# A change to a kernel

A Trainium2 kernel in raw Bass. Each change is traced through the code before it is run; then its result is given, and at the end why.

## The inputs

From the reference program:

~~~python
kernel_name = 'mk_dlrm_tower_d1_rec_r8_8725f2'
~~~

The reference program's inputs, by name, type and shape:

~~~text
dense_ctx: float32 [1024, 16]
ids: int32 [1024, 32]
tbl_0: float32 [1250, 16]
tbl_1: float32 [1000, 16]
tbl_2: float32 [1000, 16]
tbl_3: float32 [1000, 16]
tbl_4: float32 [125000, 16]
tbl_5: float32 [1250, 16]
tbl_6: float32 [12500, 16]
tbl_7: float32 [1000, 16]
tbl_8: float32 [1000, 16]
tbl_9: float32 [12500, 16]
tbl_10: float32 [1000, 16]
tbl_11: float32 [12500, 16]
tbl_12: float32 [12500, 16]
tbl_13: float32 [12500, 16]
tbl_14: float32 [1000, 16]
tbl_15: float32 [1250, 16]
tbl_16: float32 [1000, 16]
tbl_17: float32 [125000, 16]
tbl_18: float32 [1250, 16]
tbl_19: float32 [1000, 16]
tbl_20: float32 [12500, 16]
tbl_21: float32 [12500, 16]
tbl_22: float32 [12500, 16]
tbl_23: float32 [1250, 16]
tbl_24: float32 [125000, 16]
tbl_25: float32 [1000, 16]
tbl_26: float32 [125000, 16]
tbl_27: float32 [1000, 16]
tbl_28: float32 [12500, 16]
tbl_29: float32 [125000, 16]
tbl_30: float32 [1250, 16]
tbl_31: float32 [1000, 16]
W_top1: float32 [208, 512]
b_top1: float32 [512]
W_top2: float32 [512, 256]
b_top2: float32 [256]
W_top3: float32 [256, 1]
L0_rec_W0: float32 [32, 32, 64]
L0_rec_W1: float32 [32, 64, 64]
L0_rec_W2: float32 [32, 64, 64]
~~~

## The kernel

This version passes the check below.

~~~python
from contextlib import ExitStack
import numpy as np
import concourse.bass as bass
from concourse import mybir
F32 = mybir.dt.float32
I32 = mybir.dt.int32
U32 = mybir.dt.uint32
ALU = mybir.AluOpType
ACT = mybir.ActivationFunctionType
AX_X = mybir.AxisListType.X
P = 128
FIELDS = 32
DIM = 16
BATCH = 1024
MAPS = 64
SAMPLES = 64
COLS = SAMPLES * DIM
HALF = 512
SH = SAMPLES // 2
STREAMS = BATCH // SAMPLES
TB = 2 * SAMPLES
TILES = BATCH // TB
GROUPS = P // FIELDS
GATHERS = SAMPLES // GROUPS
ROWS = 2 * FIELDS
NCH = FIELDS * MAPS // P
BASES = [1, 5, 9, 13, 0, 2, 3, 4, 6, 7, 8, 10, 11, 12, 14, 15]
L0CH = 4
H1, H2 = 512, 256
DENSE = 16
ZD_ROWS = MAPS + DENSE
Y_ROW = 96
ZD_BUFS = 3
ZG_BUFS = 4
DMA_RING = 8192
ORDER = [(0, 0), (0, 1), (1, 0), (0, 2), (1, 1)]
for _t in range(1, TILES):
    ORDER += [(2 * _t, 0), (2 * _t - 1, 2), (2 * _t, 1), (2 * _t + 1, 0), (2 * _t, 2), (2 * _t + 1, 1)]
ORDER += [(STREAMS - 1, 2)]
HEAD = 5
POOL_CHUNKS = {(0, 0): 0, (1, 0): 0, (0, 1): 4, (1, 1): 4, (0, 2): 2, (1, 2): 2}
POOL_CHUNKS_FIRST = {(0, 0): 0, (1, 0): 0, (0, 1): 2, (1, 1): 4, (0, 2): 2, (1, 2): 2}
SUMS_AFTER = [5, 5, 4]
GATHERS_FIRST = 24
GATHERS_EARLY = 8
GATHERS_AFTER = {(1, 2): [2, 3], (0, 1): [2, 2, 2, 4], (0, 2): [2, 2], (1, 1): [3, 3, 2, 5]}
GATHERS_AFTER_FIRST = {(1, 2): [2, 3], (0, 1): [2, 6], (0, 2): [2, 2], (1, 1): [3, 3, 2, 5]}
class Plan:
    def __init__(self):
        self.dve, self.pool, self.merged = [], [], []
        nd = ng = 0
        for stream, layer in ORDER:
            n = L0CH if layer == 0 else NCH
            split = n - (POOL_CHUNKS if stream > 1 else POOL_CHUNKS_FIRST)[stream % 2, layer]
            dve = [("dve", nd + i, j, min(2, split - j)) for i, j in enumerate(range(0, split, 2))]
            pool = [("pool", ng + i, j, 1) for i, j in enumerate(range(split, n))]
            merged, taken = [], 0
            for i, item in enumerate(dve):
                merged.append(item)
                while taken < len(pool) and (taken + 1) * len(dve) <= (i + 1) * (len(pool) + 1):
                    merged.append(pool[taken])
                    taken += 1
            self.dve.append(dve)
            self.pool.append(pool)
            self.merged.append(merged + pool[taken:])
            nd += len(dve)
            ng += len(pool)
PLAN = Plan()
def phase_of(stream, layer):
    return ORDER.index((stream, layer))
def before_in_slot(q):
    same = [x for x in range(q) if ORDER[x][0] % 2 == ORDER[q][0] % 2]
    return same[-1] if same else None
def sums_at():
    items = [(q, x) for q in range(len(ORDER)) for x in range(len(PLAN.dve[q]))]
    at = []
    for q, (_, layer) in enumerate(ORDER):
        i = items.index((q, len(PLAN.dve[q]) - 1)) + SUMS_AFTER[layer]
        at.append(items[i] if i < len(items) else None)
    return at
def evacuations(q):
    return sum(layer < 2 for _, layer in ORDER[:q + 1])
def build_cin_tower(nc, ids, dense_t, tables, w0a, w0b, w12, wtop1, btop1, wtop2, btop2, wtop3, eye, out):
    with ExitStack() as ctx:
        def sb(name, shape, dt=F32):
            return ctx.enter_context(nc.sbuf_tensor(name, shape, dt))
        def psum(name, shape):
            return ctx.enter_context(nc.psum_tensor(name, shape, F32))
        def sem(name):
            return ctx.enter_context(nc.semaphore(name))
        rolled = sb("rolled", [P, 2, NCH, COLS])
        zd = sb("zd", [P, ZD_BUFS, 2, COLS])
        zg = sb("zg", [P, ZG_BUFS, COLS])
        xk_sb = sb("xk_sb", [P, 2, COLS])
        base = sb("base", [P, COLS])
        relu_ab = sb("relu_ab", [P, 2, HALF])
        emb = sb("emb", [P, 2, GATHERS * DIM])
        ids_sb = sb("ids_sb", [P, 1 + STREAMS * GATHERS], I32)
        index = sb("index", [P, STREAMS * GATHERS], I32)
        w0 = sb("w0", [P, L0CH + 1, MAPS])
        w12_sb = sb("w12_sb", [P, 2, NCH, MAPS])
        wt1a = sb("wt1a", [P, H1])
        wt1b = sb("wt1b", [ZD_ROWS, H1])
        wt2 = sb("wt2", [P, H1 // P, H2])
        wt3 = sb("wt3", [P, H2 // P])
        bt1 = sb("bt1", [P, H1 // P])
        bt2 = sb("bt2", [P, H2 // P])
        eye_sb = sb("eye_sb", [P, P])
        zpart = sb("zpart", [P, 2, 3, 2, SH])
        z01 = sb("z01", [P, TB])
        z2d_y = sb("z2d_y", [P, BATCH])
        h1 = sb("h1", [P, H1 // P, TB])
        h2 = sb("h2", [P, H2 // P, TB])
        z2d, y_sb = z2d_y[0:ZD_ROWS, :], z2d_y[Y_ROW:Y_ROW + 1, :]
        w0rev = zg[:, 0, 0:L0CH * MAPS].rearrange("p (j k) -> p j k", k=MAPS)
        acc = psum("acc", [P, 2, HALF])
        xk_ps = psum("xk_ps", [P, 2, COLS])
        stage = psum("stage", [P, HALF])
        mlp = psum("mlp", [P, HALF])
        scratch = nc.dram_tensor("x0_scratch", [STREAMS, ROWS, COLS], F32, kind="Internal").ap()
        first_ids_in = sem("first_ids_in")
        later_ids_in = sem("later_ids_in")
        first_index = sem("first_index")
        later_index = sem("later_index")
        w0_in = sem("w0_in")
        w0_ready = sem("w0_ready")
        const_in = sem("const_in")
        const_count = 16 * 10
        gathered = [sem("gathered_a"), sem("gathered_b")]
        scratch_in = [sem("scratch_a_in"), sem("scratch_b_in")]
        base_in = sem("base_in")
        rolled_in = [[sem(f"rolled_{'ab'[s]}{j}_in") for j in range(NCH)] for s in range(2)]
        base_ps = sem("base_ps")
        squares_ready = sem("squares_ready")
        zd_ready = sem("zd_ready")
        zd_used = sem("zd_used")
        zg_ready = sem("zg_ready")
        zg_used = sem("zg_used")
        xk_ps_ready = sem("xk_ps_ready")
        xk_sb_ready = sem("xk_sb_ready")
        relu_ready = sem("relu_ready")
        reduced = sem("reduced")
        zsum_done = sem("zsum_done")
        zsum_sb = sem("zsum_sb")
        h1_done = sem("h1_done")
        h1_sb = sem("h1_sb")
        h2_done = sem("h2_done")
        h2_sb = sem("h2_sb")
        y_done = sem("y_done")
        y_ready = sem("y_ready")
        last_z01_done = sem("last_z01_done")
        last_z01_sb = sem("last_z01_sb")
        last_z2_done = sem("last_z2_done")
        last_z2_sb = sem("last_z2_sb")
        last_h1_done = sem("last_h1_done")
        last_h1_sb = sem("last_h1_sb")
        last_h2_done = sem("last_h2_done")
        last_h2_sb = sem("last_h2_sb")
        out_done = sem("out_done")
        block = ctx.enter_context(nc.Block())
        def repeated(x, w):
            return bass.AP(x.tensor, x.offset, [x.ap[0], [0, w], x.ap[-1]])
        def by_half(x):
            return x.rearrange("p (s h b) -> p s h b", s=2, h=2)
        last_h1_bank = [xk_ps[:, 0, 0:TB], xk_ps[:, 0, HALF:HALF + TB], stage[:, 0:TB], acc[:, 0, 0:TB]]
        last_h2_bank = [mlp[:, 0:TB], acc[:, 1, 0:TB]]
        last_y_bank = xk_ps[0:1, 0, 0:TB]
        @block.sync
        def _(sp):
            def store_scratch(i):
                sp.wait_ge(gathered[i % 2], 16 * GATHERS * (i // 2 + 1))
                for copy in range(2):
                    sp.dma_start(scratch[i, copy * FIELDS:(copy + 1) * FIELDS, :].rearrange(
                        "f (g c) -> (f g) c", g=GROUPS), emb[:, i % 2, :]).then_inc(scratch_in[i % 2], 16)
            def rows_from(first, i, step):
                return bass.AP(scratch.tensor, scratch.offset + (i * ROWS + first) * COLS,
                               [[COLS, FIELDS], [step * COLS, GROUPS], [1, COLS]])
            def load_stream(i):
                s = i % 2
                sp.wait_ge(scratch_in[s], 32 * (i // 2 + 1))
                if i > 0:
                    sp.wait_ge(base_ps, 2 * i)
                    sp.wait_ge(squares_ready, i)
                sp.dma_start(base[:, :], rows_from(0, i, 0)).then_inc(base_in, 16)
                order = PLAN.merged[phase_of(i - 2, 2) if i > 1 else phase_of(i, 1)]
                for who, n, first, w in order:
                    if i > 1:
                        sp.wait_ge(zd_ready if who == "dve" else zg_ready, n + 1)
                    for j in range(first, first + w):
                        sp.dma_start(rolled[:, s, j, :], rows_from(BASES[j], i, 1)).then_inc(rolled_in[s][j], 16)
            sp.dma_start(ids_sb[:, 0:1 + GATHERS], ids[:, 0:1 + GATHERS]).then_inc(first_ids_in, 16)
            sp.dma_start(ids_sb[:, 1 + GATHERS:], ids[:, 1 + GATHERS:]).then_inc(later_ids_in, 16)
            sp.dma_start(w0[:, :, :], w0a).then_inc(w0_in, 16)
            sp.dma_start(w0rev, w0b).then_inc(w0_in, 16)
            sp.dma_start(w12_sb[:, 0, :, :], w12[0]).then_inc(const_in, 16)
            sp.dma_start(w12_sb[:, 1, :, :], w12[1]).then_inc(const_in, 16)
            sp.dma_start(eye_sb[:, :], eye).then_inc(const_in, 16)
            sp.dma_start(wt1a[:, :], wtop1[0:P, :]).then_inc(const_in, 16)
            sp.dma_start(wt1b[:, :], wtop1[P:P + ZD_ROWS, :]).then_inc(const_in, 16)
            sp.dma_start(wt2[:, :, :], wtop2.rearrange("(c p) n -> p c n", p=P)).then_inc(const_in, 16)
            sp.dma_start(wt3[:, :], wtop3).then_inc(const_in, 16)
            sp.dma_start(bt1[:, :], btop1).then_inc(const_in, 16)
            sp.dma_start(bt2[:, :], btop2).then_inc(const_in, 16)
            sp.dma_start(z2d[MAPS:ZD_ROWS, :], dense_t).then_inc(const_in, 16)
            for i in range(STREAMS):
                store_scratch(i)
                load_stream(i)
            sp.wait_ge(y_ready, TILES)
            sp.dma_start(out.rearrange("b o -> o b"), y_sb[:, :]).then_inc(out_done, 16)
            sp.wait_ge(out_done, 16)
        @block.gpsimd
        def _(pool):
            def gather(g):
                i, c = g // GATHERS, g % GATHERS
                if c == 0:
                    if i == 1:
                        pool.wait_ge(later_index, 1)
                    if i > 1:
                        pool.wait_ge(scratch_in[i % 2], 32 * (i // 2))
                pool.indirect_dma_start(emb[:, i % 2, c * DIM:(c + 1) * DIM], None, tables,
                                        bass.IndirectOffsetOnAxis(index[:, g:g + 1].bitcast(U32), 0)
                                        ).then_inc(gathered[i % 2], 16)
            def product(q, n, j):
                stream, layer = ORDER[q]
                s = stream % 2
                if n >= ZG_BUFS:
                    pool.wait_ge(zg_used, n - ZG_BUFS + 1)
                if layer == 1:
                    pool.wait_ge(rolled_in[s][j], 16 * (stream // 2 + 1))
                nc.gpsimd.tensor_tensor(zg[:, n % ZG_BUFS, :], rolled[:, s, j, :], xk_sb[:, s, :],
                                        ALU.mult).then_inc(zg_ready, 1)
            total = STREAMS * GATHERS
            pool.wait_ge(first_index, 1)
            done = 0
            def gathers(n):
                nonlocal done
                for g in range(done, min(total, done + n)):
                    gather(g)
                    done = g + 1
            gathers(GATHERS_FIRST)
            pool.wait_ge(zd_ready, len(PLAN.dve[0]))
            gathers(GATHERS_EARLY)
            for q, (stream, layer) in enumerate(ORDER):
                if PLAN.pool[q]:
                    pool.wait_ge(xk_sb_ready, 4 * evacuations(before_in_slot(q)))
                for x, (_, n, j, _) in enumerate(PLAN.pool[q]):
                    product(q, n, j)
                    gathers((GATHERS_AFTER if stream > 1 else GATHERS_AFTER_FIRST)[stream % 2, layer][x])
        @block.vector
        def _(dve):
            dve.wait_ge(first_ids_in, 16)
            nc.vector.tensor_tensor(index[:, 0:GATHERS], ids_sb[:, 1:1 + GATHERS],
                                    ids_sb[:, 0:1].to_broadcast([P, GATHERS]), ALU.add).then_inc(first_index, 1)
            dve.wait_ge(later_ids_in, 16)
            nc.vector.tensor_tensor(index[:, GATHERS:], ids_sb[:, 1 + GATHERS:],
                                    ids_sb[:, 0:1].to_broadcast([P, (STREAMS - 1) * GATHERS]),
                                    ALU.add).then_inc(later_index, 1)
            dve.wait_ge(w0_in, 32)
            nc.vector.tensor_tensor(w0[:, 0:L0CH, :], w0[:, 0:L0CH, :], w0rev,
                                    ALU.add).then_inc(w0_ready, 1)
            def reduce_d(q):
                stream, layer = ORDER[q]
                s, t = stream % 2, stream // 2
                if layer == 0 and s == 0 and t > 1:
                    dve.wait_ge(zsum_done, t - 1)
                dve.wait_ge(relu_ready, q + 1)
                nc.vector.tensor_reduce(zpart[:, t % 2, layer, s, :],
                                        relu_ab[:, s, :].rearrange("p (b d) -> p b d", d=DIM),
                                        AX_X, ALU.add).then_inc(reduced, 1)
            sums = sums_at()
            for q, (stream, layer) in enumerate(ORDER):
                s = stream % 2
                if layer == 0:
                    dve.wait_ge(base_ps, 2 * (stream + 1))
                else:
                    dve.wait_ge(xk_ps_ready, 4 * evacuations(before_in_slot(q)))
                for x, (_, n, j, w) in enumerate(PLAN.dve[q]):
                    if n >= ZD_BUFS:
                        dve.wait_ge(zd_used, n - ZD_BUFS + 1)
                    for c in range(j, j + w):
                        if layer == 0 or (layer == 1 and c >= L0CH):
                            dve.wait_ge(rolled_in[s][c], 16 * (stream // 2 + 1))
                    nc.vector.tensor_tensor(zd[:, n % ZD_BUFS, 0:w, :], rolled[:, s, j:j + w, :],
                                            repeated(xk_ps[:, s, :], w), ALU.mult).then_inc(zd_ready, 1)
                    for r in range(q):
                        if sums[r] == (q, x):
                            reduce_d(r)
            for r in range(len(ORDER)):
                if sums[r] is None:
                    reduce_d(r)
        @block.scalar
        def _(act):
            def base_to_ps(i):
                s = i % 2
                act.wait_ge(base_in, 16 * (i + 1))
                for h in range(2):
                    nc.scalar.copy(xk_ps[:, s, h * HALF:(h + 1) * HALF],
                                   base[:, h * HALF:(h + 1) * HALF]).then_inc(base_ps, 1)
                nc.scalar.activation(xk_sb[:, s, :], base[:, :], ACT.Square).then_inc(squares_ready, 1)
            def evacuate(q):
                stream, layer = ORDER[q]
                s = stream % 2
                who, n, _, _ = PLAN.merged[q][-1]
                act.wait_ge(zd_used if who == "dve" else zg_used, n + 1)
                if layer < 2:
                    for dst, ready in ((xk_ps, xk_ps_ready), (xk_sb, xk_sb_ready)):
                        for h in range(2):
                            for copy in range(2):
                                nc.scalar.activation(
                                    dst[copy * MAPS:(copy + 1) * MAPS, s, h * HALF:(h + 1) * HALF],
                                    acc[h * MAPS:(h + 1) * MAPS, s, :], ACT.Relu).then_inc(ready, 1)
                before = before_in_slot(q)
                if before is not None:
                    act.wait_ge(reduced, before + 1)
                nc.scalar.activation(relu_ab[:, s, :], acc[:, s, :], ACT.Relu).then_inc(relu_ready, 1)
            def zsum_to_sb(m):
                act.wait_ge(zsum_done, m + 1)
                nc.scalar.copy(z01[:, :], mlp[:, 0:TB]).then_inc(zsum_sb, 1)
                nc.scalar.copy(z2d[0:MAPS, m * TB:(m + 1) * TB], mlp[0:MAPS, TB:2 * TB]).then_inc(zsum_sb, 1)
            def h1_to_sb(m):
                act.wait_ge(h1_done, m + 1)
                for c in range(H1 // P):
                    nc.scalar.activation(h1[:, c, :], mlp[:, c * TB:(c + 1) * TB], ACT.Relu,
                                         bias=bt1[:, c:c + 1]).then_inc(h1_sb, 1)
            def h2_to_sb(m):
                act.wait_ge(h2_done, m + 1)
                for c in range(H2 // P):
                    nc.scalar.activation(h2[:, c, :], mlp[:, c * TB:(c + 1) * TB], ACT.Relu,
                                         bias=bt2[:, c:c + 1]).then_inc(h2_sb, 1)
            def y_to_sb(m):
                act.wait_ge(y_done, m + 1)
                nc.scalar.copy(y_sb[:, m * TB:(m + 1) * TB], mlp[0:1, 0:TB]).then_inc(y_ready, 1)
            base_to_ps(0)
            evacuate(0)
            base_to_ps(1)
            for q in range(1, len(ORDER)):
                stream, layer = ORDER[q]
                k = (q - HEAD) % 6 if q >= HEAD else None
                m = (q - HEAD) // 6
                if q == HEAD:
                    act.wait_ge(const_in, const_count)
                if k == 4:
                    h1_to_sb(m)
                if k == 5:
                    h2_to_sb(m)
                    y_to_sb(m)
                evacuate(q)
                if k == 2:
                    zsum_to_sb(m)
                if layer == 2 and stream + 2 < STREAMS:
                    base_to_ps(stream + 2)
            act.wait_ge(last_z01_done, 1)
            nc.scalar.copy(z01[:, :], stage[:, 0:TB]).then_inc(last_z01_sb, 1)
            m = TILES - 1
            act.wait_ge(last_z2_done, 1)
            nc.scalar.copy(z2d[0:MAPS, m * TB:], mlp[0:MAPS, TB:2 * TB]).then_inc(last_z2_sb, 1)
            for c in range(H1 // P):
                act.wait_ge(last_h1_done, c + 1)
                nc.scalar.activation(h1[:, c, :], last_h1_bank[c], ACT.Relu, bias=bt1[:, c:c + 1]
                                     ).then_inc(last_h1_sb, 1)
            for c in range(H2 // P):
                act.wait_ge(last_h2_done, c + 1)
                nc.scalar.activation(h2[:, c, :], last_h2_bank[c], ACT.Relu, bias=bt2[:, c:c + 1]
                                     ).then_inc(last_h2_sb, 1)
            act.wait_ge(y_done, TILES)
            nc.scalar.copy(y_sb[:, m * TB:], last_y_bank).then_inc(y_ready, 1)
        @block.tensor
        def _(pe):
            def phase(q, **between):
                stream, layer = ORDER[q]
                s = stream % 2
                merged = PLAN.merged[q]
                before = before_in_slot(q)
                if before is not None:
                    pe.wait_ge(relu_ready, before + 1)
                for i, (who, n, j, w) in enumerate(merged):
                    pe.wait_ge(zd_ready if who == "dve" else zg_ready, n + 1)
                    for c in range(w):
                        weights = w0[:, j + c, :] if layer == 0 else w12_sb[:, layer - 1, j + c, :]
                        z = zd[:, n % ZD_BUFS, c, :] if who == "dve" else zg[:, n % ZG_BUFS, :]
                        for h in range(2):
                            end = nc.tensor.matmul(acc[h * MAPS:(h + 1) * MAPS, s, :], weights,
                                                   z[:, h * HALF:(h + 1) * HALF],
                                                   start=(i == 0 and c == 0),
                                                   stop=(i == len(merged) - 1 and c == w - 1))
                    end.then_inc(zd_used if who == "dve" else zg_used, 1)
                    if layer == 0 and i == 0:
                        pe.wait_ge(squares_ready, stream + 1)
                        for h in range(2):
                            nc.tensor.matmul(acc[h * MAPS:(h + 1) * MAPS, s, :], w0[:, L0CH, :],
                                             xk_sb[:, s, h * HALF:(h + 1) * HALF], start=False, stop=False)
                    if "early" in between and i == 0:
                        between["early"]()
                    if "late" in between and i == len(merged) * 2 // 3:
                        between["late"]()
            def half_sums(m, dst, layer):
                for h in range(2):
                    end = nc.tensor.matmul(by_half(dst)[:, :, h, :], eye_sb[:, h * MAPS:(h + 1) * MAPS],
                                           zpart[:, m % 2, layer, :, :], start=True, stop=True)
                return end
            def zsum(m):
                pe.wait_ge(reduced, phase_of(2 * m + 1, 2) + 1)
                if m > 0:
                    pe.wait_ge(y_ready, m)
                half_sums(m, mlp[0:MAPS, 0:TB], 0)
                half_sums(m, mlp[MAPS:P, 0:TB], 1)
                half_sums(m, mlp[0:MAPS, TB:2 * TB], 2).then_inc(zsum_done, 1)
            def mlp1(m):
                pe.wait_ge(zsum_sb, 2 * (m + 1))
                for c in range(H1 // P):
                    dst = mlp[:, c * TB:(c + 1) * TB]
                    nc.tensor.matmul(dst, wt1a[:, c * P:(c + 1) * P], z01[:, :], start=True, stop=False)
                    end = nc.tensor.matmul(dst, wt1b[:, c * P:(c + 1) * P], z2d[:, m * TB:(m + 1) * TB],
                                           start=False, stop=True)
                end.then_inc(h1_done, 1)
            def mlp2(m):
                pe.wait_ge(h1_sb, 4 * (m + 1))
                for c in range(H2 // P):
                    for k in range(H1 // P):
                        end = nc.tensor.matmul(mlp[:, c * TB:(c + 1) * TB], wt2[:, k, c * P:(c + 1) * P],
                                               h1[:, k, :], start=(k == 0), stop=(k == H1 // P - 1))
                end.then_inc(h2_done, 1)
            def mlp3(m):
                pe.wait_ge(h2_sb, 2 * (m + 1))
                for k in range(H2 // P):
                    end = nc.tensor.matmul(mlp[0:1, 0:TB], wt3[:, k:k + 1], h2[:, k, :],
                                           start=(k == 0), stop=(k == H2 // P - 1))
                end.then_inc(y_done, 1)
            pe.wait_ge(w0_ready, 1)
            pe.wait_ge(const_in, const_count)
            def last_sums():
                pe.wait_ge(reduced, phase_of(STREAMS - 1, 1) + 1)
                half_sums(TILES - 1, stage[0:MAPS, 0:TB], 0)
                half_sums(TILES - 1, stage[MAPS:P, 0:TB], 1).then_inc(last_z01_done, 1)
            for q in range(HEAD):
                phase(q)
            for m in range(TILES - 1):
                q = HEAD + 6 * m
                phase(q)
                phase(q + 1)
                phase(q + 2)
                zsum(m)
                phase(q + 3)
                phase(q + 4, late=lambda: mlp1(m))
                phase(q + 5, early=lambda: mlp2(m), late=lambda: mlp3(m))
            phase(len(ORDER) - 1, late=last_sums)
            m = TILES - 1
            pe.wait_ge(last_z01_sb, 1)
            pe.wait_ge(relu_ready, len(ORDER) - 1)
            for c in range(H1 // P):
                nc.tensor.matmul(last_h1_bank[c], wt1a[:, c * P:(c + 1) * P], z01[:, :], start=True, stop=False)
            pe.wait_ge(y_ready, m)
            pe.wait_ge(reduced, len(ORDER))
            half_sums(m, mlp[0:MAPS, TB:2 * TB], 2).then_inc(last_z2_done, 1)
            pe.wait_ge(last_z2_sb, 1)
            for c in range(H1 // P):
                nc.tensor.matmul(last_h1_bank[c], wt1b[:, c * P:(c + 1) * P], z2d[:, m * TB:],
                                 start=False, stop=True).then_inc(last_h1_done, 1)
            for k in range(H1 // P):
                pe.wait_ge(last_h1_sb, k + 1)
                for c in range(H2 // P):
                    end = nc.tensor.matmul(last_h2_bank[c], wt2[:, k, c * P:(c + 1) * P], h1[:, k, :],
                                           start=(k == 0), stop=(k == H1 // P - 1))
                    if k == H1 // P - 1:
                        end.then_inc(last_h2_done, 1)
            for k in range(H2 // P):
                pe.wait_ge(last_h2_sb, k + 1)
                end = nc.tensor.matmul(last_y_bank, wt3[:, k:k + 1], h2[:, k, :],
                                       start=(k == 0), stop=(k == H2 // P - 1))
            end.then_inc(y_done, 1)
def layout(inputs):
    p = np.arange(P)
    base = np.array(BASES)
    m = (base[:, None] + p[None, :] % 4 + p[None, :] // 4) % FIELDS
    h = np.broadcast_to(p % MAPS, m.shape)
    w12 = np.stack([np.asarray(inputs[f"L0_rec_W{n}"])[m, h].transpose(1, 0, 2) for n in (1, 2)])
    W0 = np.asarray(inputs["L0_rec_W0"])
    h0 = np.broadcast_to(p // 4, m.shape)
    w0a = np.zeros((P, L0CH + 1, MAPS), np.float32)
    w0a[:, 0:L0CH] = W0[m, h0].transpose(1, 0, 2)[:, 0:L0CH]
    w0a[0:P:4, L0CH] = W0[np.arange(FIELDS), np.arange(FIELDS)]
    w0b = np.array(W0[h0, m].transpose(1, 0, 2)[:, 0:L0CH])
    w0b[3:P:4, L0CH - 1] = 0.0
    tables = [np.asarray(inputs[f"tbl_{f}"]) for f in range(FIELDS)]
    first = np.concatenate([[0], np.cumsum([len(x) for x in tables])[:-1]]).astype(np.int32)
    ids = np.asarray(inputs["ids"]).reshape(STREAMS, GROUPS, GATHERS, FIELDS).transpose(3, 1, 0, 2)
    ids = np.concatenate([np.repeat(first, GROUPS)[:, None], ids.reshape(P, STREAMS * GATHERS)], axis=1)
    return {
        "ids": ids.astype(np.int32),
        "dense_t": np.asarray(inputs["dense_ctx"]).T,
        "tables": np.concatenate(tables),
        "w0a": w0a, "w0b": w0b, "w12": w12,
        "wtop1": np.asarray(inputs["W_top1"]), "btop1": np.asarray(inputs["b_top1"]).reshape(-1, P).T,
        "wtop2": np.asarray(inputs["W_top2"]), "btop2": np.asarray(inputs["b_top2"]).reshape(-1, P).T,
        "wtop3": np.asarray(inputs["W_top3"]).reshape(-1, P).T,
        "eye": np.eye(P, dtype=np.float32),
    }
def kernel(**inputs):
    from concourse import bacc
    from concourse.bass_utils import run_bass_kernel_spmd
    arrays = {f"{k}_in": np.ascontiguousarray(v) for k, v in layout(inputs).items()}
    nc = bacc.Bacc("TRN2", target_bir_lowering=False, num_devices=1,
                   dynamic_dma_scratch_size=DMA_RING)
    aps = {k[:-3]: nc.dram_tensor(k, v.shape, mybir.dt.from_np(v.dtype), kind="ExternalInput").ap()
           for k, v in arrays.items()}
    out = nc.dram_tensor("y_out", (BATCH, 1), F32, kind="ExternalOutput").ap()
    build_cin_tower(nc, out=out, **aps)
    r = run_bass_kernel_spmd(nc, [arrays], core_ids=[0])
    return r.results[0]["y_out"]
~~~

## The check

Each version is built for the chip and then run in the instruction-level simulator with its race detector on. The run must end, and the outputs must be finite and agree with the reference within bounds. A version can fail by a data race, a semaphore race, a deadlock, NaN or inf, wrong values, a read of memory that it has not written, or a refusal by the build. The simulator fills memory that was never written with NaN and refuses most reads of bytes that still belong to an earlier tile.

## Change 1, to the kernel above

~~~diff
--- before.py
+++ after.py
@@ -33,7 +33,7 @@
 ZD_BUFS = 3
 ZG_BUFS = 4
 DMA_RING = 8192
-ORDER = [(0, 0), (0, 1), (1, 0), (0, 2), (1, 1)]
+ORDER = [(0, 0), (0, 1), (0, 2), (1, 0), (1, 1)]
 for _t in range(1, TILES):
     ORDER += [(2 * _t, 0), (2 * _t - 1, 2), (2 * _t, 1), (2 * _t + 1, 0), (2 * _t, 2), (2 * _t + 1, 1)]
 ORDER += [(STREAMS - 1, 2)]
@@ -42,9 +42,9 @@
 POOL_CHUNKS_FIRST = {(0, 0): 0, (1, 0): 0, (0, 1): 2, (1, 1): 4, (0, 2): 2, (1, 2): 2}
 SUMS_AFTER = [5, 5, 4]
 GATHERS_FIRST = 24
-GATHERS_EARLY = 8
+GATHERS_EARLY = 4
 GATHERS_AFTER = {(1, 2): [2, 3], (0, 1): [2, 2, 2, 4], (0, 2): [2, 2], (1, 1): [3, 3, 2, 5]}
-GATHERS_AFTER_FIRST = {(1, 2): [2, 3], (0, 1): [2, 6], (0, 2): [2, 2], (1, 1): [3, 3, 2, 5]}
+GATHERS_AFTER_FIRST = {(1, 2): [2, 3], (0, 1): [3, 5], (0, 2): [2, 2], (1, 1): [3, 3, 2, 5]}
 class Plan:
     def __init__(self):
         self.dve, self.pool, self.merged = [], [], []
~~~

### Trace

1. The diff, in order.
   - `ORDER`'s head swaps positions 2 and 3, giving q2=(0,2), q3=(1,0). Everything indexed by q follows: `Plan`, `before_in_slot`, `evacuations`, `sums_at`, and the waits on `xk_sb_ready`, `xk_ps_ready`, `relu_ready` and `reduced`.
   - `GATHERS_EARLY` goes 8 to 4 (`emb`, `gathered`).
   - `GATHERS_AFTER_FIRST[(0,1)]` goes [2,6] to [3,5].

2. Plan by hand.
   - NCH = 32·64/128 = 16.
   - DVE items: q0 2 (n 0-1), q1 7 (2-8), q2 7 (9-15), q3 2 (16-17), q4 6 (18-23).
   - Pool items: q1 n=0,1; q2 n=2,3; q3 none; q4 n=4..7.
   - In-slot predecessors: q1→0, q2→1, q3→none, q4→3.
   - Evacuations with layer < 2: through q0 1, q1 2, q2 2, q3 3.

3. Do the sums still run in order? With `SUMS_AFTER`, r=0 lands at item 1+5=6, (1,4). r=1 lands at 8+5=13, (2,4). r=2 lands at 15+4=19, (4,1), and r=3 at 17+5=22, (4,4). They ascend. `evacuate(2)` waits `reduced` >= 2, which (2,4) supplies after `relu_ready` >= 2 from `evacuate(1)`. No circle here.

4. Can stream 1 arrive with fewer early gathers? Pool issues 24, then 4, so 28 in all. `store_scratch(1)` needs gathers 16..31. They arrive in q1: 28+3=31 after the first product, 31+5=36 after the second. Those products wait `xk_sb_ready` >= 4, met by `evacuate(0)`, which precedes `base_to_ps(1)`. Their `rolled` chunks come from `load_stream(0)`, which waits on no product when i=0. Gathers 32 and up wait `scratch_in[0]` >= 32, met by stream 0's two stores. Stream 1 loads, `base_in` reaches 32, and `base_to_ps(1)` proceeds.

5. q1 and q2.
   - `evacuate(1)` raises `xk_sb_ready` and `xk_ps_ready` to 8, exactly what q2 asks on Pool and DVE (4·2).
   - PE waits `relu_ready` >= 2 before reusing `acc` slot 0.
   - Pool's q2 products are followed by [2,2], taking the gathers to 40. `zg` holds n=0..3 without a reuse wait.
   - The tensors read in these phases are therefore ready.

6. What does the scalar queue do after q2? `if layer == 2 and stream + 2 < STREAMS: base_to_ps(stream + 2)` now fires at q=2, before `evacuate(3)`. It begins with `act.wait_ge(base_in, 16 * (i + 1))`, which is 48 for i=2. Formerly this call came after q3, with (1,0) already evacuated at q2.

7. Who brings `base_in` to 48? `load_stream(2)` does, after `store_scratch(2)`, which waits `gathered[0]` >= 16·16·2 = 512. That needs all 32 even-stream gathers, g=0..15 and g=32..47. Pool has issued 40, up to g=39, so only 8 of stream 2's 16 are out. `gathered_a` stops at 256+128 = 384.

8. Where do the remaining gathers come from? q3 has no Pool items, so neither its wait nor its gather loop runs. q4=(1,1) begins with `pool.wait_ge(xk_sb_ready, 4 * evacuations(3))`, i.e. 12, ahead of any product or gather. The value is 8, and the next four increments belong to `evacuate(3)`, queued on ScalarE behind the blocked `base_to_ps(2)`. The Trainium skill states that the ScalarE queue is strict FIFO, and these waits stand in the queue's program order.

9. Could some other path break the circle?
   - DVE can compute q3 (`base_ps` >= 4 is met), and PE can accumulate it. DVE then stops at q4 on `xk_ps_ready` >= 12, also from `evacuate(3)`.
   - SP stops in `store_scratch(2)`.
   - No other engine increments `gathered` or `base_in`.
   - The old order had 44 gathers by (0,2), and (1,1) needed only the evacuation at q2. Its q4 products could therefore issue gathers 44..47 while ScalarE waited. The swap removed that escape.

10. Does anything fail before the stop? Stream 2 never reaches `rolled`, `base` or `xk_ps`. Its gathers into `emb` slot 0 follow the completed scratch stores. q3 uses slot 1 of `acc`, `xk_ps` and `rolled`, each behind its own wait, and no write to slot 1 precedes its data. `reduced` and `relu_ready` keep one increment per q in order. No race or bad read appears in the prefix.

11. Weighing: the circle is ScalarE (`base_in` 48) → SP (`gathered_a` 512) → Pool (`xk_sb_ready` 12) → ScalarE's `evacuate(3)`. It rests on fixed counts and queue order, so it holds on every schedule. The forecast is a run that never ends, stopping with four of five head phases processed at most.

Verdict before the run: it deadlocks (chance of passing: 2 in 100).

### Result

The version deadlocked.

~~~text
DeadlockException: Deadlock detected!
simulate(): machine quiescent with 17 timeline(s) still parked — deadlock:
  core 0 I-111: parked on SemWait { wait: SyncWait { sync_type: semaphore, id: 107, ant_name: Some("gathered_a"), wait_mode: sem_ge_imm, wait_value: Some(512), wait_reg: None }, receive_overhead_ns: 0 }
  core 0 I-1694: parked on SemWait { wait: SyncWait { sync_type: semaphore, id: 150, ant_name: Some("xk_ps_ready"), wait_mode: sem_ge_imm, wait_value: Some(12), wait_reg: None }, receive_overhead_ns: 11 }
  core 0 I-2492: parked on SemWait { wait: SyncWait { sync_type: semaphore, id: 111, ant_name: Some("base_in"), wait_mode: sem_ge_imm, wait_value: Some(48), wait_reg: None }, receive_overhead_ns: 8 }
[cut]
~~~

## Trying a fix

Steps 6 to 9 found this circle. `gathered_a` 512 is `store_scratch(2)` lacking gathers 40 to 47; `base_in` 48 is `base_to_ps(2)`; `xk_ps_ready` 12 is DVE awaiting `evacuate(3)`. Pool must issue 48 gathers before q4, so the two (0, 2) products must supply 12, not 4.

~~~diff
--- before.py
+++ after.py
@@ -45,5 +45,5 @@
 GATHERS_EARLY = 4
 GATHERS_AFTER = {(1, 2): [2, 3], (0, 1): [2, 2, 2, 4], (0, 2): [2, 2], (1, 1): [3, 3, 2, 5]}
-GATHERS_AFTER_FIRST = {(1, 2): [2, 3], (0, 1): [3, 5], (0, 2): [2, 2], (1, 1): [3, 3, 2, 5]}
+GATHERS_AFTER_FIRST = {(1, 2): [2, 3], (0, 1): [3, 5], (0, 2): [6, 6], (1, 1): [3, 3, 2, 5]}
 class Plan:
     def __init__(self):
~~~

Pool's count becomes 28, 31, 36, 42, 48 before q4, so `gathered_a` reaches 512 and `base_to_ps(2)` can finish ahead of `evacuate(3)`. The head then issues 61 gathers, four more than the passing kernel. Gather 64 moves into (1, 2), where it waits for `store_scratch(2)`, already free to complete; later streams follow the same pattern. The cap at 256 holds. A hidden race from the new head order is the remaining, small risk. Chance of passing: 91 in 100.

The patched version passed the check.

The run confirms that twelve gathers from the two (0, 2) products end the deadlock; the patched version was not run on a chip. It cures the fault and keeps the new order and `GATHERS_EARLY` at 4. "must supply 12" is too strong: the (0, 1) entries could supply the missing eight. ScalarE still holds `evacuate(3)` behind stream 2's base load. By the code, moving the `base_to_ps(2)` call behind `evacuate(3)` would be another way to break the circle.

## Why change 1 failed

An in-order queue may hold a wait ahead of an evacuation only if all that the wait needs can be issued without that evacuation. The rule comes from the code's counts and program order. In the passing kernel (1,0) was evacuated at q=2, before `base_to_ps(2)`, so Pool could go on. The Trainium skill's page on hangs names unsatisfiable semaphore waits as a cause, so a chip would hang too (not run).

The trace in hindsight. The forecast was right. Steps 6 to 8 decided it, and step 9 also foretold DVE's park. Recounted, the plan, the sums and the gather counts hold. The patched version passed with the `base_to_ps(2)` call left where it was, which bears out that the missing gathers close the circle. The three printed waits are those of SP, DVE and ScalarE; Pool's own wait is not among the printed lines, so its part rests on the code.

To carry over. When phases of a software pipeline are reordered, find each prefetch call tied to a phase's kind and check that its in-order queue does not put it ahead of the evacuation that the prefetch's own producers need, counting the gathers issued by then.
